# A change to a kernel

A Trainium2 kernel in raw Bass. Each change is traced through the code before it is run; then its result is given, and at the end why.

## The inputs

From the reference program:

~~~python
kernel_name = 'mk_prb_d1_jaxref_r4_eb16c9'
_drawn_inputs = setup_inputs
def setup_inputs(seed: int=0):
    np.random.seed(seed)
    _w = jnp.asarray
    def _L0_attn_setup():
        import jax, jax.numpy as jnp
        import numpy as np
        D_MODEL = 256
        STATE_DIM = 64
        BATCH = 4
        SEQ_LEN = 1024
        key = jax.random.key(seed)
        k_u, k_B, k_C = jax.random.split(key, 3)
        u = jax.random.normal(k_u, (BATCH, SEQ_LEN, D_MODEL), dtype=jnp.float32)
        log_lambda = jnp.linspace(2.94, 4.6, STATE_DIM, dtype=jnp.float32)
        B_w = jax.random.normal(k_B, (STATE_DIM, D_MODEL), dtype=jnp.float32) / np.sqrt(D_MODEL)
        C_w = jax.random.normal(k_C, (D_MODEL, STATE_DIM), dtype=jnp.float32) / np.sqrt(STATE_DIM)
        D = jnp.ones((D_MODEL,), dtype=jnp.float32)
        return {'u': u, 'log_lambda': log_lambda, 'B_w': B_w, 'C_w': C_w, 'D': D}
    _L0_attn_in = _L0_attn_setup()
    def _L0_ffn_setup():
        import jax, jax.numpy as jnp
        import numpy as np
        B, S, D, E, F = (4, 512, 256, 8, 1024)
        MIN_CAPACITY = 4
        def _make_waff():
            g = D // E
            scale = E / D
            w = np.zeros((E, D), np.float32)
            for i in range(E):
                w[i, i * g:(i + 1) * g] = scale
            return jnp.asarray(w)
        key = jax.random.key(seed)
        ks = jax.random.split(key, 6)
        inputs = jax.random.normal(ks[0], (B, S, D), dtype=jnp.float32)
        W1 = jax.random.normal(ks[1], (E, D, F), dtype=jnp.float32) * (1.0 / np.sqrt(D))
        b1 = jnp.zeros((E, F), dtype=jnp.float32)
        W2 = jax.random.normal(ks[2], (E, F, D), dtype=jnp.float32) * (1.0 / np.sqrt(F))
        b2 = jnp.zeros((E, D), dtype=jnp.float32)
        return {'inputs': inputs, 'waff': _make_waff(), 'W1': W1, 'b1': b1, 'W2': W2, 'b2': b2, 'affinity_threshold': jnp.float32(0.5)}
    _L0_ffn_in = _L0_ffn_setup()
    _d = {'L0_attn_u': _L0_attn_in['u'], 'L0_attn_log_lambda': _L0_attn_in['log_lambda'], 'L0_attn_B_w': _L0_attn_in['B_w'], 'L0_attn_C_w': _L0_attn_in['C_w'], 'L0_attn_D': _L0_attn_in['D'], 'L0_ffn_waff': _L0_ffn_in['waff'], 'L0_ffn_W1': _L0_ffn_in['W1'], 'L0_ffn_b1': _L0_ffn_in['b1'], 'L0_ffn_W2': _L0_ffn_in['W2'], 'L0_ffn_b2': _L0_ffn_in['b2'], 'L0_ffn_affinity_threshold': _L0_ffn_in['affinity_threshold']}
    _x0 = _d['L0_attn_u']
    _d['L0_attn_u'] = jax.random.normal(jax.random.fold_in(jax.random.key(seed), 1), (16, 512, 256), dtype=_x0.dtype)
    del _x0
    return _d
def setup_inputs(seed=0):
    import zlib
    import numpy as np
    out = dict(_drawn_inputs(seed))
    spreads = {'L0_attn_D': (1.0, 0.2), 'L0_ffn_b1': (0.0, 0.302), 'L0_ffn_b2': (0.0, 0.1)}
    factors = {}
    for name, (base, spread) in spreads.items():
        noise = np.random.default_rng([zlib.crc32(name.encode()), seed]).standard_normal(out[name].shape)
        drawn = base * np.exp(spread * noise) if base else spread * noise
        out[name] = jnp.asarray(drawn.astype(out[name].dtype))
    for name, factor in factors.items():
        out[name] = (out[name] * factor).astype(out[name].dtype)
    return out
~~~

## The kernel

This version passes the check below. Parts that the changes do not touch are left out, as marked.

~~~python
import concourse.bass as bass
from concourse import mybir
from contextlib import ExitStack
F32 = mybir.dt.float32
F16 = mybir.dt.float16
I32 = mybir.dt.int32
ACT = mybir.ActivationFunctionType
ALU = mybir.AluOpType
AX = mybir.AxisListType
RMAX = bass.bass_isa.ReduceOp.max
P = 128
def moe_ssm_kernel(nc, u, log_lambda, B_w, C_w, D_w, waff, W1, b1, W2, b2, threshold, out, xn_dram, base_dram, num_dram):
    B, S, D = u.shape
    N = B_w.shape[0]
    E, _, F = W1.shape
    Q = S // P
    T = B * Q
    TOKENS = B * S
    K = D // P
    C = F // P
    W = 2 * P
    NT = TOKENS // W + E - 1
    NS = 2 * NT
    PAIRS = B // 2
    UW = K * F
    assert N == 64 and B * E == P and K * F == C * D
# ... lines 27 to 30 left out
    xn_q = xn_dram.rearrange("(b q p) d -> b p q d", p=P, q=Q)
    base_q = base_dram.rearrange("(b q p) d -> b p q d", p=P, q=Q)
# ... lines 33 to 36 left out
    with ExitStack() as ctx:
# ... lines 38 to 43 left out
        whi = sb("whi", 2 * E * UW, F16)
        wlo = sb("wlo", 2 * E * UW, F16)
        ring = sb("ring", 4 * UW)
        work = sb("work", 10 * Q * D)
        ident = sb("ident", P)
        ones = sb("ones", P)
        iota_f = sb("iota_f", P)
# ... lines 51 to 57 left out
        b1t = sb("b1t", E * C)
        lam = sb("lam", 4)
        small = sb("small", 64)
        lam_c = lam[:, 3:4]
        newt = sb("newt", 2 * Q)
        stats = sb("stats", 2 * Q * 6)
        exp_w = sb("exp_w", 2 * E, I32)
        exp_h = sb("exp_h", E, I32)
        tmp_i = sb("tmp_i", 2 * E, I32)
        wnorm = sb("wnorm", E)
        thr_bc = sb("thr_bc", 1)
        mv_s = sb("mv_s", 2 * 4 * Q)
        rstd_s = sb("rstd_s", 2 * 2 * Q)
        ve_s = sb("ve_s", 2 * 2 * Q)
        ratio_all = sb("ratio_all", T)
# ... lines 73 to 78 left out
        idx_x = sb("idx_x", 8, I32)
        idx_b = sb("idx_b", 8, I32)
        bits = sb("bits", 8, I32)
        search = sb("search", 8)
        cnt = sb("cnt", 8)
        mv = [part_(mv_s, n * 4 * Q, 4 * Q) for n in range(2)]
        rstd = [part_(rstd_s, n * 2 * Q, 2 * Q) for n in range(2)]
        ve = [part_(ve_s, n * 2 * Q, 2 * Q) for n in range(2)]
        def part(t, off, n):
            return t[:, off:off + n]
        QD = Q * D
        xb = [part(work, n * QD, QD).rearrange("p (q d) -> p q d", q=Q) for n in range(4)]
        xnb = [part(work, (4 + n) * QD, QD).rearrange("p (q d) -> p q d", q=Q) for n in range(2)]
        xnt = [part(work, (6 + n) * QD, QD).rearrange("p (k s) -> p k s", k=K) for n in range(2)]
        hs = [part(work, 8 * QD + n * S, S) for n in range(2)]
        dxn = part(work, 9 * QD, QD).rearrange("p (q d) -> p q d", q=Q)
        iota_i = part(work, 9 * QD + 3 * D, P).bitcast(I32)
        num_rows = part(work, 6 * QD, S)
        idx_all = part(work, 9 * QD + P, NS).bitcast(I32)
        mask_slot = part(work, 9 * QD + P + NS, NS)
        tile_expert = part(work, 9 * QD + P + 2 * NS, NT).bitcast(I32)
# ... lines 100 to 105 stand in the diff
        st_w = hs[1][0:E, 0:D]
        st_b1 = dxn.rearrange("p q d -> p (q d)")[0:E * C, D:D + P]
        st_b2 = hs[1][0:E, D:2 * D]
        watsq = dxn.rearrange("p q d -> p (q d)")[:, 2 * D:2 * D + K * E]
        TE = T * E
# ... lines 111 to 127 stand in the diff
        h32 = part(ring, E * D, HW)
        hpar = [part(ring, E * D + HW, HW), part(work, 12 * D, HW)]
        hhi = [x[:, 0:HW // 2].bitcast(F16) for x in hpar]
        hlo = [x[:, HW // 2:HW].bitcast(F16) for x in hpar]
        bg, og, yr = [[part(work, (2 * m + n) * 2 * D, 2 * D) for n in range(2)] for m in range(3)]
        o = E * D + 2 * HW
        xg = [part(ring, o + n * 2 * D, 2 * D) for n in range(2)]
        xhi, xlo = [[part(ring, o + 4 * D + (2 * m + n) * D, D).bitcast(F16).rearrange("p (k t) -> p k t", k=K)
# ... lines 136 to 152 left out
        CQ = C // 4
        QW = CQ * W
        ps_x = [ps_s, ps_g]
        ps_o = [ps_bu, ps_num]
        s = {n: sem(n) for n in (
# ... lines 158 to 160 left out
            "dx_ok", "base_ok", "xn_out0", "xn_out1", "base_out0", "base_out1", "base_out2", "base_out3",
            "wsum_ok", "wmax_ok", "wscale_ok", "whi_ok", "wlo_ok",
            "dve_chain", "r_pool", "b1_max", "b1_bound", "xnorm_ok", "xroot_ok", "gelu_ok", "gb_ok",
            "g_pe", "g_out", "aff_used", "aff_ok", "aff_t", "oh_ok", "tri_ok", "counts_ok", "z_ok", "exp_ok", "search",
            "key_hi_ok", "hi_found", "key_lo_ok", "lo_found", "e_ok", "tile_no_ok", "planes_ok", "inverse_ok", "idx_ok",
            "kept_ok", "kept_t", "mtok_ok", "kept_e_ok", "kept_inv", "mask_ok",
            "gx0", "gx1", "gb0", "gb1", "sc0", "sc1", "ix", "ib",
            "f_xt", "f_xhi", "f_xlo", "f_h", "f_gelu", "f_hhi", "f_hlo", "f_y", "f_yr", "f_ym", "f_o",
            "gates", "num_out0", "num_out1", "num_back", "num_t", "cleared", "r_dve2", "newton", "wchain", "ratio_c")}
        block = ctx.enter_context(nc.Block())
        x_in = [s[f"x_in{n}"] for n in range(4)]
        w_in = [s[f"w_in{n}"] for n in range(4)]
        xn_out = [s[f"xn_out{n}"] for n in range(2)]
        base_out = [s[f"base_out{n}"] for n in range(4)]
        def wait(eng, sm, v):
            if not (isinstance(v, int) and v <= 0):
# ... lines 177 to 181 left out
        def _(sp):
# ... lines 183 to 198 left out
            def rows_out(bat, n):
# ... lines 200 to 202 left out
                sp.dma_start(xn_q[bass.ds(b, 1)].rearrange("a p q d -> (a p) q d"), xnb[n % 2]).then_inc(xn_out[n % 2], 16)
            def base_rows_out(bat, n):
# ... lines 205 to 207 left out
                sp.dma_start(base_q[bass.ds(b, 1)].rearrange("a p q d -> (a p) q d"), xb[n]).then_inc(base_out[n], 16)
            def rows_in(bat, n, left):
# ... lines 210 to 212 left out
                sp.dma_start(xb[n], u_q[bass.ds(b, 1)].rearrange("a p q d -> (a p) q d")).then_inc(x_in[n], 16)
            def num_out(bat, h):
# ... lines 215 to 217 left out
                sp.dma_start(num_q[bass.ds(b, 1)].rearrange("a e s -> (a e) s"), hs[h][N:NE, :]).then_inc(s[f"num_out{h}"], 16)
            def weights_in(e, w, cut_before):
# ... lines 220 to 222 left out
                src = (w1_v if w == 0 else w2_v)[bass.ds(e_, 1)].rearrange("a p k f -> (a p) k f")
                sp.dma_start(raw[n].rearrange("p (k f) -> p k f", k=K if w == 0 else C), src).then_inc(w_in[n], 16)
            def turn(i, last=False):
                for pr in range(2):
# ... lines 227 to 233 left out
                    if last and pr == 1:
# ... lines 235 to 237 left out
                        sp.dma_start(num_rows, num_dram).then_inc(s["num_back"], 16)
# ... lines 239 to 244 left out
            with sp.Fori(1, PAIRS // 2 - 1) as i:
                turn(i)
            turn(PAIRS // 2 - 1, last=True)
        @block.gpsimd
        def _(pool):
            g = nc.gpsimd
            link_n = [0]
            def link(ins):
                link_n[0] += 1
                ins.then_inc(s["r_pool"], 1)
                pool.wait_ge(s["r_pool"], link_n[0])
            link(g.memset(ident[:], 1.0))
            link(g.affine_select(out=ident[:], in_=ident[:], compare_op=ALU.is_equal, fill=0.0, base=0,
                                 pattern=[[-1, P]], channel_multiplier=1))
            link(g.memset(ones[:], 1.0))
            link(g.iota(iota_i[:], [[1, P]], base=0, channel_multiplier=0))
            link(g.tensor_copy(iota_f[:], iota_i[:]))
            link(g.iota(iota_i[:, 0:1], [[0, 1]], base=1, channel_multiplier=1))
            g.tensor_copy(pcol[:, 0:1], iota_i[:, 0:1]).then_inc(s["consts"], 1)
            pool.wait_ge(s["consts"], 1)
            def gate(before):
                wait(pool, s["gates"], before)
                g.tensor_tensor(cnt[:, 5:6], ones[:, 0:1], ones[:, 0:1], ALU.add).then_inc(s["gates"], 1)
# ... lines 268 to 271 left out
            def turn(i, last=False):
                for pr in range(2):
                    for h in range(2):
# ... lines 275 to 278 left out
                        g.tensor_tensor(dxn, xnb[h], d_bc[:].rearrange("p (a d) -> p a d", a=1).to_broadcast([P, Q, D]),
# ... lines 280 to 288 left out
            g.partition_all_reduce(small[:, 56:64], small[:, 48:56], P, RMAX).then_inc(s["b1_bound"], 1)
# ... lines 290 to 292 left out
            with pool.Fori(1, PAIRS // 2 - 1) as i:
                turn(i)
            turn(PAIRS // 2 - 1, last=True)
            gx, gb, sc = [s["gx0"], s["gx1"]], [s["gb0"], s["gb1"]], [s["sc0"], s["sc1"]]
            for n in range(2):
                pool.wait_ge(xn_out[n], 16 * (B // 2))
            for n in range(4):
                pool.wait_ge(base_out[n], 16 * (B // 4))
# ... lines 301 to 318 stand in the diff
            def step(m, r, gate_no):
                t_out, t_base = m - 5, m - 3
                if is_tile(m):
                    wait(pool, s["f_xt"], m - 1)
                    gate(gate_no)
                    g.tensor_copy(idx_x[:, 2 * r:2 * r + 2], idx_all[:, bass.ds(m * 2, 2)]).then_inc(s["ix"], 1)
# ... lines 325 to 327 left out
                    for h in range(2):
                        g.indirect_dma_start(out=xg[r % 2][:, h * D:(h + 1) * D], out_offset=None, in_=xn_dram,
                                             in_offset=bass.IndirectOffsetOnAxis(
# ... lines 331 to 337 left out
                if isinstance(m, int) and m == 3:
                    pool.wait_ge(s["mtok_ok"], 1)
                    g.tensor_tensor(e16, e16, mtok.rearrange("p (t a) -> p t a", a=1).to_broadcast([P, T, NS]),
                                    ALU.mult).then_inc(s["kept_e_ok"], 1)
                    pool.wait_ge(s["mask_ok"], 1)
                    for p in range(2):
                        g.memset(bg[p], 0.0).then_inc(s["cleared"], 1)
                    pool.wait_ge(s["cleared"], 4)
                if is_tile(t_base):
                    g.tensor_copy(idx_b[:, 2 * rb:2 * rb + 2], idx_all[:, bass.ds(t_base * 2, 2)]).then_inc(s["ib"], 1)
                if is_tile(t_out):
                    ro = (r + 3) % 4
                    for h in range(2):
                        g.indirect_dma_start(out=out_rows,
                                             out_offset=bass.IndirectOffsetOnAxis(
# ... lines 353 to 355 left out
                if is_tile(t_base):
# ... lines 357 to 359 left out
                    for h in range(2):
                        g.indirect_dma_start(out=bg[rb % 2][:, h * D:(h + 1) * D], out_offset=None, in_=base_dram,
                                             in_offset=bass.IndirectOffsetOnAxis(
# ... lines 363 to 365 left out
            gates = B
            for m in range(8):
                gates = step(m, m % 4, gates)
            with pool.Fori(2, NT // 4) as i:
                for r in range(4):
                    step(i * 4 + r, r, i * 16 + (gates - 32 + 4 * r))
            gates += 4 * (NT // 4 * 4 - 8)
            for m in range(NT // 4 * 4, NT + 5):
                gates = step(m, m % 4, gates)
# ... lines 375 to 377 left out
        def _(act):
            a = nc.scalar
            def wload(e, w, slot):
                v = (w1_v if w == 0 else w2_v)[bass.ds(e, 1)].rearrange("a p k f -> (a p) k f")
                dst = raw[slot].rearrange("p (k f) -> p k f", k=K if w == 0 else C)
# ... lines 383 to 390 left out
            a.activation(small[:, 0:E], ps_g[:, 0:E], ACT.Sqrt).then_inc(s["act_const"], 1)
            def deviation(pair, pr):
                act.wait_ge(s["stats"], pair + 1)
                a.activation(rstd[pr], ve[pr], ACT.Sqrt).then_inc(s["std"], 1)
            def high_parts(pair, pr):
                act.wait_ge(s["wscale_ok"], pair + 1)
                for w in range(2):
                    uu = pair * 2 + w
                    a.activation(whi[:, bass.ds(uu * UW, UW)], raw[2 * pr + w], ACT.Copy,
                                 scale=scale_w[:, bass.ds(uu, 1)]).then_inc(s["whi_ok"], 1)
            def weight_sums(pair, pr, loads):
                for w in range(2):
                    n = 2 * pr + w
                    act.wait_ge(w_in[n], loads)
                    a.activation(whi[:, bass.ds((pair * 2 + w) * UW, UW)], raw[n], ACT.Abs,
                                 accum_out=wsum[:, n:n + 1]).then_inc(s["wsum_ok"], 1)
            def turn(i, first=False, last=False):
                for pr in range(2):
# ... lines 409 to 411 left out
                    for h in range(2):
                        for k in range(K):
                            m = (2 * pr + h) * K + k
                            act.wait_ge(s["xt_ok"], i * (4 * K) + (m + 1))
                            if not (first and pr == 0):
                                act.wait_ge(s["bu_ok"], i * 4 + (2 * pr + h - 1))
                            a.copy(xnt[h][:, k, :], ps_t[:, k * S:(k + 1) * S]).then_inc(s["xt_out"], 1)
                    if first and pr == 0:
# ... lines 420 to 425 stand in the diff
                            act.wait_ge(s[f"num_out{h}"], i * 32 + 16 * pr)
                        a.copy(hs[h][N:NE, :], bu_bank[h][N:NE, :]).then_inc(s["num_ok"], 1)
                    if not (last and pr == 1):
                        deviation(pair + 1, 1 - pr)
            deviation(0, 0)
            weight_sums(0, 0, 16)
            turn(0, first=True)
# ... lines 433 to 440 stand in the diff
            bias, total, above, shift = [search[:, n:n + 1] for n in range(4)]
            chain = [0]
            def then(ins):
                chain[0] += 1
# ... lines 445 to 454 left out
            act.wait_ge(s["key_hi_ok"], 1)
            find(key_hi, 14, s["hi_found"])
            act.wait_ge(s["key_lo_ok"], 1)
            find(key_hi, 16, s["lo_found"])
            def split_x(j, p):
# ... lines 460 to 462 left out
                a.activation(xhi[p].rearrange("p k t -> p (k t)"), ps_x[p][:, 0:K * W], ACT.Copy,
                             scale=XS).then_inc(s["f_xhi"], 1)
            def hidden(j):
                e = act.value_load(tile_expert[0:1, bass.ds(j, 1)], min_val=0, max_val=E - 1)
                for qt in range(4):
# ... lines 468 to 470 left out
                    for c in range(qt * CQ, (qt + 1) * CQ):
                        ins = a.activation(h32[:, c * W:(c + 1) * W], ps_h[qt][:, c % CQ * W:(c % CQ + 1) * W], ACT.Gelu,
                                           bias=b1t[:, bass.ds(e * C + c, 1)], scale=inv_in[:, bass.ds(e, 1)])
                    ins.then_inc(s["f_gelu"], 1)
            act.wait_ge(s["idx_ok"], 1)
# ... lines 476 to 486 left out
        def _(pe):
# ... lines 488 to 498 left out
            t.transpose(ps_g[:, 64:64 + E * C], st_b1, ident[0:E * C, 0:E * C]).then_inc(s["pe_const"], 1)
            t.matmul(ps_g[:, 128:128 + D], ones[0:E, :], st_b2, start=True, stop=True).then_inc(s["pe_const"], 1)
            pe.wait_ge(s["dve_const"], 1)
            for k in range(K):
                last = t.matmul(ps_g[:, 0:E], ones[:], watsq[:, k * E:(k + 1) * E], start=(k == 0), stop=(k == K - 1))
            last.then_inc(s["pe_const"], 1)
            def turn(i):
                for pr in range(2):
                    pair = i * 2 + pr
                    for h in range(2):
                        bat = i * 4 + (2 * pr + h)
                        pe.wait_ge(s["xn_ok"], bat + 1)
                        for k in range(K):
                            if not (isinstance(i, int) and i == 0 and pr == 0 and h == 0):
                                pe.wait_ge(s["xt_out"], bat * K + (k + 1 - K))
                            for q in range(Q):
                                last = t.transpose(ps_t[:, k * S + q * P:k * S + (q + 1) * P],
# ... lines 516 to 540 left out
            pe.wait_ge(s["num_back"], 16)
# ... lines 542 to 545 left out
            last.then_inc(s["num_t"], 1)
# ... lines 547 to 560 left out
            t.matmul(ps_t[:, S:S + 1], ones[:], small[:, 16:17], start=True, stop=True).then_inc(s["aff_t"], 1)
# ... lines 562 to 565 left out
            pe.wait_ge(s["tri_ok"], 1)
            t.matmul(ps_s[:, 0:TE], tri16, oh16, start=True, stop=True)
            t.matmul(ps_bu[:, 0:TE], ones16, oh16, start=True, stop=True).then_inc(s["counts_ok"], 1)
            for e in range(1, E):
                masked(e)
            for tt in range(T):
                if tt % (T // 4) == 0:
                    pe.wait_ge(s["planes_ok"], 1 + tt // (T // 4))
                    pe.wait_ge(s["tile_no_ok"], 1 + tt // (T // 4))
                last = t.matmul(ps_s[:, 0:2 * NS], lo16[:, tt, :], v16[:, :, tt, :], start=(tt == 0), stop=(tt == T - 1))
            last.then_inc(s["inverse_ok"], 1)
# ... lines 577 to 613 left out
            def down(j, p):
# ... lines 615 to 618 left out
                for h in range(2):
                    for c in range(C):
# ... lines 621 to 625 left out
                        hh = hhi[p][:, c * W + h * P:c * W + (h + 1) * P]
                        hl = hlo[p][:, c * W + h * P:c * W + (h + 1) * P]
                        t.matmul(dst, hh, wh, start=(c == 0), stop=False)
                        t.matmul(dst, hh, wl, start=False, stop=False)
                        last = t.matmul(dst, hl, wh, start=False, stop=(c == C - 1))
                last.then_inc(s["f_y"], 1)
            pe.wait_ge(s["idx_ok"], 1)
# ... lines 633 to 652 left out
        def _(dve):
            v = nc.vector
            link_n = [0]
            def link(ins):
                link_n[0] += 1
                ins.then_inc(s["dve_chain"], 1)
                dve.wait_ge(s["dve_chain"], link_n[0])
            def power_of_two(dst, src, n, exps):
                link(v.tensor_scalar(exps, src.bitcast(I32), 23, None, ALU.logical_shift_right))
                link(v.tensor_scalar(exps, exps, -1.0, 268.0, ALU.mult, ALU.add))
                link(v.tensor_scalar(exps, exps, 250.0, 4.0, ALU.min, ALU.max))
                link(v.tensor_scalar(dst.bitcast(I32), exps, 23, None, ALU.logical_shift_left))
            def stats_of(pair, nb, first, between=lambda h: None):
                pr = nb // 2
                for h in range(2):
# ... lines 668 to 672 left out
                    for q in range(Q):
                        c = (h * Q + q) * 6
                        last = v.bn_stats(stats[:, c:c + 6], xb[n][:, q, :])
                    if h == 1:
                        last.then_inc(s["r_dve2"], 1)
                    between(h)
                dve.wait_ge(s["r_dve2"], pair * 2 + 1)
                v.memset(cnt[:, 4:5], 0.0)
                for c in range(2 * Q):
                    last = v.bn_aggr(mv[pr][:, 2 * c:2 * c + 2], stats[:, c * 6:(c + 1) * 6])
                last.then_inc(s["r_dve2"], 1)
                dve.wait_ge(s["r_dve2"], pair * 2 + 2)
                v.tensor_scalar(ve[pr], mv[pr].rearrange("p (t m) -> p t m", m=2)[:, :, 1],
                                EPS, None, ALU.add).then_inc(s["stats"], 1)
            def rstd_of(pair, pr, between=lambda n: None):
                r_ = rstd[pr]
                v_ = ve[pr]
                nw = s["newton"]
                dve.wait_ge(s["std"], pair + 1)
                v.reciprocal(r_, r_).then_inc(nw, 1)
                between(0)
                dve.wait_ge(nw, pair * 5 + 1)
                v.tensor_tensor(newt[:, :], r_, r_, ALU.mult).then_inc(nw, 1)
                between(1)
                dve.wait_ge(nw, pair * 5 + 2)
                v.tensor_tensor(newt[:, :], newt[:, :], v_, ALU.mult).then_inc(nw, 1)
                between(2)
                dve.wait_ge(nw, pair * 5 + 3)
                v.tensor_scalar(newt[:, :], newt[:, :], -0.5, 1.5, ALU.mult, ALU.add).then_inc(nw, 1)
                between(3)
                dve.wait_ge(nw, pair * 5 + 4)
                v.tensor_tensor(r_, r_, newt[:, :], ALU.mult).then_inc(nw, 1)
                dve.wait_ge(nw, pair * 5 + 5)
                v.tensor_tensor(newt[:, :], mv[pr].rearrange("p (t m) -> p t m", m=2)[:, :, 1], r_,
                                ALU.mult).then_inc(s["ratio_c"], 1)
                dve.wait_ge(s["ratio_c"], pair + 1)
                v.tensor_tensor(ratio_all[:, bass.ds(pair * (2 * Q), 2 * Q)], newt[:, :], r_, ALU.mult)
            def weight_scales(pair, pr, steps=False):
                ws = s["wchain"]
                ex = exp_w[:, bass.ds(pair * 2, 2)]
                def step(n):
                    if n == 0:
                        dve.wait_ge(s["wmax_ok"], pair * 2 + 2)
                        v.tensor_scalar(ex, wmax[:, 2 * pr:2 * pr + 2].bitcast(I32), 23, None,
                                        ALU.logical_shift_right).then_inc(ws, 1)
# ... lines 718 to 723 left out
                    else:
                        v.tensor_scalar(scale_w[:, bass.ds(pair * 2, 2)].bitcast(I32), ex, 23, None,
# ... lines 726 to 730 left out
            def low_part(pair, pr, w):
                uu = pair * 2 + w
                dve.wait_ge(s["whi_ok"], uu + 1)
                v.scalar_tensor_tensor(out=wlo[:, bass.ds(uu * UW, UW)], in0=raw[2 * pr + w],
                                       scalar=scale_w[:, bass.ds(uu, 1)], in1=whi[:, bass.ds(uu * UW, UW)],
                                       op0=ALU.mult, op1=ALU.subtract).then_inc(s["wlo_ok"], 1)
            def add_y(bat, n):
                dve.wait_ge(s["y_ok"], bat + 1)
                dve.wait_ge(s["dx_ok"], bat * 2 + 2)
                xf = xb[n].rearrange("p q d -> p (q d)")
                if n % 2 == 0:
                    v.tensor_tensor(xf, ps_y[:, :], xf, ALU.add).then_inc(s["base_ok"], 1)
                else:
# ... lines 744 to 752 stand in the diff
                        if not (first and pr == 0):
                            dve.wait_ge(s["xt_ok"], (bat - 1) * K)
                            dve.wait_ge(s["dx_ok"], (bat - 2) * 2 + 1)
                            dve.wait_ge(xn_out[h], pair * 16)
                        for q in range(Q):
                            tt = h * Q + q
                            ins = v.tensor_scalar(xnb[h][:, q, :], xb[n][:, q, :], mv[pr][:, 2 * tt:2 * tt + 1],
                                                  rstd[pr][:, tt:tt + 1], ALU.subtract, ALU.mult)
# ... lines 761 to 768 stand in the diff
                                             ALU.mult, ALU.add).then_inc(s["scan_ok"], 1)
# ... lines 770 to 778 stand in the diff
                        low_part(0, 0, 0)
                        low_part(0, 0, 1)
                    for h in range(2):
                        add_y(i * 4 + (2 * pr + h), 2 * pr + h)
# ... lines 783 to 793 left out
            link(v.reciprocal(lam[:, 3:4], lam[:, 2:3]))
            dve.wait_ge(s["act_const"], 2)
            v.tensor_copy(b1t[:, :], ps_g[:, 64:64 + E * C])
            v.tensor_copy(c_bc[:, :], ps_g[:, 128:128 + D])
            link(v.tensor_scalar(small[:, 8:16], small[:, 0:8], 1e-30, None, ALU.max))
            link(v.reciprocal(small[:, 24:32], small[:, 8:16]))
            link(v.tensor_tensor(small[:, 32:40], small[:, 24:32], ps_g[:, 0:E], ALU.mult))
            link(v.tensor_tensor(small[:, 8:16], small[:, 0:8], small[:, 32:40], ALU.add))
            link(v.tensor_scalar(wnorm[:, :], small[:, 8:16], 0.5, None, ALU.mult))
            v.memset(cnt[:, 0:1], 0.0).then_inc(s["dve_const"], 1)
            dve.wait_ge(s["dve_const"], 2)
            v.tensor_reduce(small[:, 48:56], b1t[:, :].rearrange("p (e c) -> p e c", c=C), AX.X, ALU.max,
                            apply_absolute_value=True).then_inc(s["b1_max"], 1)
            rstd_of(0, 0)
            turn(0, first=True)
            with dve.Fori(1, PAIRS // 2 - 1) as i:
                turn(i)
# ... lines 811 to 834 stand in the diff
            z, cap = small[:, 19:20], small[:, 21:22]
            link(v.tensor_scalar(small[:, 18:19], ps_t[:, S:S + 1], 1.0 / (TOKENS * E), None, ALU.mult))
            v.tensor_tensor(z, small[:, 18:19], thr_bc[:, :], ALU.subtract).then_inc(s["z_ok"], 1)
            link(v.tensor_copy(a_rows, ps_t[:, 0:S]))
            link(v.tensor_scalar(eq_rows, a_rows, 0.0, 0.0, ALU.is_ge, ALU.add, accum_out=cnt[:, 2:3]))
            dve.wait_ge(s["exp_ok"], 1)
            link(v.tensor_scalar(small[:, 17:18], small[:, 20:21], 1.0, None, ALU.add))
            link(v.reciprocal(small[:, 18:19], small[:, 17:18]))
            link(v.tensor_scalar(cap, small[:, 18:19], float(S), None, ALU.mult))
            link(v.tensor_copy(tmp_i[:, 0:1], cap))
            link(v.tensor_copy(small[:, 17:18], tmp_i[:, 0:1]))
            link(v.tensor_tensor(small[:, 18:19], small[:, 17:18], cap, ALU.is_gt))
            link(v.tensor_tensor(cap, small[:, 17:18], small[:, 18:19], ALU.subtract))
            link(v.tensor_scalar(cap, cap, 4.0, float(S), ALU.max, ALU.min))
            sign, kth, kneg = small[:, 22:23], small[:, 23:24], small[:, 17:18]
            link(v.tensor_tensor(kneg, cnt[:, 2:3], cap, ALU.is_lt))
            link(v.tensor_scalar(sign, kneg, -2.0, 1.0, ALU.mult, ALU.add))
            link(v.tensor_scalar(small[:, 18:19], cap, -2.0, float(S + 1), ALU.mult, ALU.add))
            link(v.scalar_tensor_tensor(out=kth, in0=small[:, 18:19], scalar=kneg, in1=cap, op0=ALU.mult, op1=ALU.add))
            v.tensor_scalar(search[:, 3:4], kth, -2.0, float(S + 1), ALU.mult, ALU.add)
            v.memset(search[:, 0:1], -(2.0 ** 13 - 0.5))
# ... lines 856 to 864 stand in the diff
            link(v.tensor_scalar(tmp_i[:, 0:E], ew[:, :, 0], -1.0, 254.0 - 11.0, ALU.mult, ALU.add))
            link(v.tensor_scalar(tmp_i[:, 0:E], tmp_i[:, 0:E], 1.0, None, ALU.max))
            link(v.tensor_scalar(inv_in[:, :].bitcast(I32), tmp_i[:, 0:E], 23, None, ALU.logical_shift_left))
            link(v.scalar_tensor_tensor(out=small[:, 48:56], in0=inv_in[:, :], scalar=float(D) * 2.0 ** 15 * XS,
                                        in1=small[:, 56:64], op0=ALU.mult, op1=ALU.add))
            power_of_two(h_scale[:, :], small[:, 48:56], E, exp_h[:, :])
            link(v.scalar_tensor_tensor(out=tmp_i[:, 0:E], in0=ew[:, :, 1], scalar=-1.0, in1=exp_h[:, :],
                                        op0=ALU.mult, op1=ALU.subtract))
            link(v.tensor_scalar(tmp_i[:, 0:E], tmp_i[:, 0:E], 381.0, None, ALU.add))
            link(v.tensor_scalar(tmp_i[:, 0:E], tmp_i[:, 0:E], 1.0, 254.0, ALU.max, ALU.min))
            link(v.tensor_scalar(inv_out[:, :].bitcast(I32), tmp_i[:, 0:E], 23, None, ALU.logical_shift_left))
            dve.wait_ge(s["gelu_ok"], 1)
            gv = gelu_b.rearrange("p (e c) -> p e c", c=C)
            hb = h_scale[:, :].rearrange("p (e a) -> p e a", a=1).to_broadcast([P, E, C])
            link(v.tensor_tensor(gv, gv, hb, ALU.mult))
            link(v.tensor_copy(gb16[:, 0:E * C], gelu_b))
            v.tensor_tensor(gb16[:, E * C:2 * E * C], gelu_b, gb16[:, 0:E * C], ALU.subtract).then_inc(s["gb_ok"], 1)
# ... lines 882 to 885 left out
            link(v.tensor_reduce(rowmax, te(aff), AX.X, ALU.max))
            link(v.tensor_tensor(te(den), te(aff), bt_(rowmax), ALU.subtract))
            link(v.tensor_scalar(small[:, 40:48], iota_f[:, 0:E], -1.0, float(E), ALU.mult, ALU.add))
            link(v.scalar_tensor_tensor(out=te(rden), in0=te(den), scalar=NEAR, in1=be_(small[:, 40:48]),
                                        op0=ALU.is_ge, op1=ALU.mult))
            link(v.tensor_reduce(best, te(rden), AX.X, ALU.max))
# ... lines 892 to 912 stand in the diff
            link(v.tensor_tensor(pos4, pos4, oh16, ALU.mult))
            link(v.tensor_reduce(pos, te(pos4), AX.X, ALU.add))
            link(v.tensor_copy(pos_i, pos))
            v.tensor_scalar(hi_i, pos_i, 7, None, ALU.logical_shift_right)
            link(v.tensor_scalar(lo_i, pos_i, P - 1, None, ALU.bitwise_and))
            v.tensor_copy(hi_f, hi_i)
            link(v.tensor_copy(lo_f, lo_i))
            def half_tile(half):
                ts = slice(half * T // 2, (half + 1) * T // 2)
                v.tensor_tensor(e16[:, ts, :], iota_f[:, 0:NS].rearrange("p (a j) -> p a j", a=1).to_broadcast([P, T // 2, NS]),
                                hi_f[:, ts].rearrange("p (t a) -> p t a", a=1).to_broadcast([P, T // 2, NS]),
                                ALU.is_equal).then_inc(s["e_ok"], 1)
            def place(quarter):
                ts = slice(quarter * T // 4, (quarter + 1) * T // 4)
# ... lines 927 to 938 stand in the diff
            for quarter in range(4):
                place(quarter)
            tc = tcmp.rearrange("p (j e) -> p j e", e=E)
            link(v.tensor_tensor(tc, iota_f[:, 0:NT].rearrange("p (j a) -> p j a", a=1).to_broadcast([P, NT, E]),
                                 t_incl.rearrange("p (a e) -> p a e", a=1).to_broadcast([P, NT, E]), ALU.is_ge))
            te_f = mask_slot[:, 0:NT]
            link(v.tensor_reduce(te_f, tc, AX.X, ALU.add))
            link(v.tensor_scalar(te_f, te_f, float(E - 1), None, ALU.min))
            link(v.tensor_copy(tile_expert, te_f))
            dve.wait_ge(s["inverse_ok"], 1)
            iv = mask_slot
            link(v.tensor_scalar(iv, ps_s[:, 0:NS], 0.5, float(4 * TOKENS), ALU.is_lt, ALU.mult))
            link(v.tensor_tensor(iv, ps_s[:, 0:NS], iv, ALU.add))
            link(v.scalar_tensor_tensor(out=iv, in0=ps_s[:, NS:2 * NS], scalar=float(P), in1=iv, op0=ALU.mult, op1=ALU.add))
            link(v.tensor_scalar(iv, iv, -1.0, None, ALU.add))
            v.tensor_copy(idx_all, iv).then_inc(s["idx_ok"], 1)
# ... lines 955 to 959 left out
            def kept():
                dve.wait_ge(s["lo_found"], 1)
                thr = small[:, 26:27]
# ... lines 963 to 969 left out
                link(v.tensor_scalar(gt, a_rows, thr, 0.0, ALU.is_gt, ALU.add, accum_out=cnt[:, 3:4]))
                link(v.tensor_tensor(small[:, 27:28], cap, cnt[:, 3:4], ALU.subtract))
                link(v.tensor_scalar(eq_rows, a_rows, thr, None, ALU.is_equal))
                link(v.tensor_tensor_scan(a_rows, ones[:, 0:1].to_broadcast([P, S]), eq_rows, 0.0, ALU.mult, ALU.add))
                link(v.scalar_tensor_tensor(out=eq_rows, in0=a_rows, scalar=small[:, 27:28], in1=eq_rows,
                                            op0=ALU.is_le, op1=ALU.mult))
                v.tensor_tensor(eq_rows, eq_rows, gt, ALU.add).then_inc(s["kept_ok"], 1)
            def kept_half_tiles():
                dve.wait_ge(s["kept_t"], 1)
                link(v.tensor_tensor(aff, ps_num[:, 0:S], oh16, ALU.mult))
                v.tensor_reduce(mtok, te(aff), AX.X, ALU.add).then_inc(s["mtok_ok"], 1)
# ... lines 981 to 988 left out
            def x_low(j, p):
                dve.wait_ge(s["f_xhi"], j + 1)
                v.scalar_tensor_tensor(out=xlo[p].rearrange("p k t -> p (k t)"), in0=ps_x[p][:, 0:K * W], scalar=XS,
                                       in1=xhi[p].rearrange("p k t -> p (k t)"), op0=ALU.mult,
                                       op1=ALU.subtract).then_inc(s["f_xlo"], 1)
            def h_parts(j, p):
                e = dve.value_load(tile_expert[0:1, bass.ds(j, 1)], min_val=0, max_val=E - 1)
                for qt in range(4):
# ... lines 997 to 1000 left out
                    v.tensor_scalar(hhi[p][:, cs], h32[:, cs], h_scale[:, bass.ds(e, 1)], None,
                                    ALU.mult).then_inc(s["f_hhi"], 1)
                    dve.wait_ge(s["f_hhi"], j * 4 + (1 + qt))
                    v.scalar_tensor_tensor(out=hlo[p][:, cs], in0=h32[:, cs], scalar=h_scale[:, bass.ds(e, 1)],
                                           in1=hhi[p][:, cs], op0=ALU.mult, op1=ALU.subtract).then_inc(s["f_hlo"], 1)
            def result(j, p, k):
                e = dve.value_load(tile_expert[0:1, bass.ds(j, 1)], min_val=0, max_val=E - 1)
                dve.wait_ge(s["f_y"], j + 1)
                halves = [slice(h * D, (h + 1) * D) for h in range(2)]
                for hs_ in halves:
                    last = v.scalar_tensor_tensor(out=yr[p][:, hs_], in0=ps_o[p][:, hs_], scalar=inv_out[:, bass.ds(e, 1)],
                                                  in1=g_bc[:, bass.ds(e * D, D)], op0=ALU.mult, op1=ALU.subtract)
# ... lines 1013 to 1015 left out
                for h, hs_ in enumerate(halves):
                    last = v.scalar_tensor_tensor(out=yr[p][:, hs_], in0=yr[p][:, hs_],
                                                  scalar=mask_slot[:, bass.ds(j * 2 + h, 1)], in1=bg[p][:, hs_],
# ... lines 1019 to 1049 left out
def kernel(**inputs):
# ... lines 1051 to 1065 left out
    base = nc.dram_tensor("base_rows", rows, F32).ap()
# ... lines 1067 to 1070 left out
~~~

## The check

Each version is built for the chip and then run in the instruction-level simulator with its race detector on. The run must end, and the outputs must be finite and agree with the reference within bounds. A version can fail by a data race, a semaphore race, a deadlock, NaN or inf, wrong values, a read of memory that it has not written, or a refusal by the build. The simulator fills memory that was never written with NaN and refuses most reads of bytes that still belong to an earlier tile.

## Change 1, to the kernel above

~~~diff
--- before.py
+++ after.py
@@ -100,6 +100,7 @@
         gb16 = part(work, 9 * QD + P + 2 * NS + NT, E * C).bitcast(F16)
         ones16 = part(work, 9 * QD + 2 * D, P // 2).bitcast(F16)
         tri16 = part(work, 9 * QD + 2 * D + P // 2, P // 2).bitcast(F16)
+        neg16 = part(work, 9 * QD + 2 * D + P, P // 2).bitcast(F16)
         raw = [part(ring, n * UW, UW) for n in range(4)]
         st_b = dxn.rearrange("p q d -> p (q d)")[0:N, 0:D]
         st_c = hs[0][:, 0:K * 2 * N].rearrange("p (k r n) -> p k r n", k=K, r=2)
@@ -111,17 +112,18 @@
         aff, a_rows, eq_rows = [part(work, n * TE, TE) for n in range(3)]
         oh16 = part(work, 3 * TE, TE // 2).bitcast(F16)
         o = 3 * TE + TE // 2
-        (xnorm, sq0, sq1, ratio, best, rowmax, pos, hi_f, lo_f, tnum, mtok) = [part(work, o + n * T, T) for n in range(11)]
-        pos_i, hi_i, lo_i = [part(work, o + (11 + n) * T, T).bitcast(I32) for n in range(3)]
+        (best, rowmax, pos, hi_f, lo_f, tnum, mtok) = [part(work, o + n * T, T) for n in range(7)]
+        pos_i, hi_i, lo_i = [part(work, o + (7 + n) * T, T).bitcast(I32) for n in range(3)]
         o += 14 * T
         lo16 = part(work, o, T * P // 2).bitcast(F16).rearrange("p (t l) -> p t l", l=P)
         e16 = part(work, o + T * P // 2, T * NS // 2).bitcast(F16).rearrange("p (t j) -> p t j", j=NS)
         diff, cnt_e, scan_e, pos4 = [part(work, o + n * TE, TE) for n in range(4)]
-        den, rden = [part(work, 7 * QD + n * TE, TE) for n in range(2)]
+        den, rden = [part(ring, n * TE, TE) for n in range(2)]
+        xnorm, sq0, sq1, ratio = [part(ring, 2 * TE + n * T, T) for n in range(4)]
         v16 = part(ring, 4 * UW - T * NS, T * NS).bitcast(F16).rearrange("p (r t j) -> p r t j", r=2, j=NS)
         g_bc = part(ring, 0, E * D)
         tcmp = part(ring, E * D, NT * E)
-        gelu_b = part(work, 6 * QD + S, E * C)
+        gelu_b = part(ring, 2 * TE + 4 * T, E * C)
         key_hi = part(ring, E * D + NT * E, S)
         signs = part(ring, E * D + NT * E + S, S // 2).bitcast(F16)
         HW = C * W
@@ -301,18 +303,20 @@
             link(g.tensor_copy(ones16, ones[:]))
             link(g.iota(iota_i[:, 0:T], [[1, Q], [Q, B]], base=0, channel_multiplier=0))
             link(g.tensor_copy(tnum, iota_i[:, 0:T]))
-            g.affine_select(out=tri16, in_=ones16, compare_op=ALU.is_gt, fill=0.0, base=0,
-                            pattern=[[1, P]], channel_multiplier=-1).then_inc(s["tri_ok"], 1)
+            link(g.tensor_scalar(neg16, ones[:], -1.0, None, ALU.mult))
+            g.affine_select(out=tri16, in_=neg16, compare_op=ALU.is_ge, fill=0.0, base=0,
+                            pattern=[[-1, P]], channel_multiplier=1).then_inc(s["tri_ok"], 1)
             for quarter in range(4):
                 pool.wait_ge(s["e_ok"], 1 + quarter // 2)
                 ts = slice(quarter * T // 4, (quarter + 1) * T // 4)
                 g.tensor_tensor(v16[:, 1, ts, :], e16[:, ts, :],
                                 tnum[:, ts].rearrange("p (t a) -> p t a", a=1).to_broadcast([P, T // 4, NS]),
                                 ALU.mult).then_inc(s["tile_no_ok"], 1)
-            pool.wait_ge(s["idx_ok"], 1)
+            pool.wait_ge(s["inverse_ok"], 1)
             for p in range(2):
                 g.memset(xg[p], 0.0).then_inc(s["cleared"], 1)
             pool.wait_ge(s["cleared"], 2)
+            pool.wait_ge(s["idx_ok"], 1)
             bound = pool.to_reg(TOKENS - 1)
             def is_tile(j):
                 return not isinstance(j, int) or 0 <= j < NT
@@ -420,6 +424,9 @@
                         high_parts(pair, pr)
                     if not (last and pr == 1):
                         weight_sums(pair + 1, 1 - pr, i * 16 + 16 * (1 + pr))
+                    if last and pr == 1:
+                        act.wait_ge(s["xnorm_ok"], 1)
+                        a.activation(sq0, xnorm, ACT.Sqrt).then_inc(s["xroot_ok"], 1)
                     for h in range(2):
                         act.wait_ge(s["bu_ok"], i * 4 + (2 * pr + h + 1))
                         if not (first and pr == 0):
@@ -433,8 +440,6 @@
             with act.Fori(1, PAIRS // 2 - 1) as i:
                 turn(i)
             turn(PAIRS // 2 - 1, last=True)
-            act.wait_ge(s["xnorm_ok"], 1)
-            a.activation(sq0, xnorm, ACT.Sqrt).then_inc(s["xroot_ok"], 1)
             a.activation(gelu_b, b1t[:, :], ACT.Gelu).then_inc(s["gelu_ok"], 1)
             act.wait_ge(s["z_ok"], 1)
             a.activation(small[:, 20:21], small[:, 19:20], ACT.Exp, scale=-1.0).then_inc(s["exp_ok"], 1)
@@ -744,9 +749,30 @@
                     v.tensor_tensor(xf[:, 0:2 * D], ps_s[:, 0:2 * D], xf[:, 0:2 * D], ALU.add)
                     v.tensor_tensor(xf[:, 2 * D:4 * D], ps_g[:, 0:2 * D], xf[:, 2 * D:4 * D],
                                     ALU.add).then_inc(s["base_ok"], 1)
+            def te(x):
+                return x.rearrange("p (t e) -> p t e", e=E)
+            def bt_(x):
+                return x.rearrange("p (t a) -> p t a", a=1).to_broadcast([P, T, E])
+            def be_(x):
+                return x.rearrange("p (a e) -> p a e", a=1).to_broadcast([P, T, E])
+            def square_norms():
+                v.tensor_copy(xnorm.rearrange("p (q b) -> p q b", q=Q),
+                              ratio_all[:, :].rearrange("p (b q) -> p q b", q=Q)).then_inc(s["xnorm_ok"], 1)
+            def norms():
+                dve.wait_ge(s["xroot_ok"], 1)
+                link(v.tensor_scalar(sq1, sq0, 1e-30, None, ALU.max))
+                link(v.reciprocal(ratio, sq1))
+                link(v.tensor_tensor(sq1, ratio, xnorm, ALU.mult))
+                link(v.tensor_tensor(ratio, sq1, sq0, ALU.add))
+                link(v.tensor_scalar(xnorm, ratio, 0.5 * float(D) ** 0.5, None, ALU.mult))
+            def denominators():
+                link(v.tensor_tensor(te(den), bt_(xnorm), be_(wnorm[:, :]), ALU.mult))
+                link(v.tensor_scalar(den, den, 1e-9, None, ALU.add))
             def turn(i, first=False, last=False):
                 for pr in range(2):
                     pair = i * 2 + pr
+                    if last and pr == 1:
+                        square_norms()
                     for h in range(2):
                         n = 2 * pr + h
                         bat = i * 4 + n
@@ -761,8 +787,7 @@
                         ins.then_inc(s["xn_ok"], 1)
                     if not (first and pr == 0):
                         low_part(pair, pr, 0)
-                        if not (last and pr == 1):
-                            low_part(pair, pr, 1)
+                        low_part(pair, pr, 1)
                     def states(h):
                         dve.wait_ge(s["bu_ok"], i * 4 + (2 * pr + h + 1))
                         v.tensor_tensor_scan(hs[h][0:N, :], lam_c[0:N, :].to_broadcast([N, S]), bu_bank[h][0:N, :], 0.0,
@@ -770,9 +795,11 @@
                     if first and pr == 0:
                         weight_scales(0, 0)
                     if last and pr == 1:
+                        norms()
                         states(0)
+                        denominators()
                         states(1)
-                        low_part(pair, pr, 1)
+                        link(v.reciprocal(rden, den))
                     else:
                         stats_of(pair + 1, 2 * (1 - pr), i * 16 + 16 * (1 + pr), states)
                     if first and pr == 0:
@@ -811,24 +838,7 @@
             turn(PAIRS // 2 - 1, last=True)
             for n in range(2):
                 dve.wait_ge(base_out[n], 16 * (B // 4))
-            def te(x):
-                return x.rearrange("p (t e) -> p t e", e=E)
-            def bt_(x):
-                return x.rearrange("p (t a) -> p t a", a=1).to_broadcast([P, T, E])
-            def be_(x):
-                return x.rearrange("p (a e) -> p a e", a=1).to_broadcast([P, T, E])
-            v.tensor_copy(xnorm.rearrange("p (q b) -> p q b", q=Q),
-                          ratio_all[:, :].rearrange("p (b q) -> p q b", q=Q)).then_inc(s["xnorm_ok"], 1)
-            dve.wait_ge(s["xroot_ok"], 1)
-            link(v.tensor_scalar(sq1, sq0, 1e-30, None, ALU.max))
-            link(v.reciprocal(ratio, sq1))
-            link(v.tensor_tensor(sq1, ratio, xnorm, ALU.mult))
-            link(v.tensor_tensor(ratio, sq1, sq0, ALU.add))
-            link(v.tensor_scalar(xnorm, ratio, 0.5 * float(D) ** 0.5, None, ALU.mult))
-            link(v.tensor_tensor(te(den), bt_(xnorm), be_(wnorm[:, :]), ALU.mult))
-            link(v.tensor_scalar(den, den, 1e-9, None, ALU.add))
             dve.wait_ge(s["num_t"], 1)
-            link(v.reciprocal(rden, den))
             link(v.tensor_tensor(aff, ps_num[:, 0:TE], rden, ALU.mult))
             v.tensor_reduce(small[:, 16:17], aff, AX.X, ALU.add).then_inc(s["aff_ok"], 1)
             dve.wait_ge(s["aff_t"], 1)
@@ -856,9 +866,10 @@
             link(v.tensor_scalar(eq_rows, a_rows, sign, 0.0, ALU.mult, ALU.add))
             key_i = rden.bitcast(I32)
             link(v.tensor_scalar(key_i, eq_rows.bitcast(I32), 16, None, ALU.arith_shift_right))
-            link(v.tensor_copy(key_hi, key_i))
+            v.tensor_copy(key_hi, key_i).then_inc(s["key_hi_ok"], 1)
+            dve.wait_ge(s["key_hi_ok"], 1)
             link(v.tensor_scalar(key_i, eq_rows.bitcast(I32), 0xFFFF, None, ALU.bitwise_and))
-            v.tensor_copy(eq_rows, key_i).then_inc(s["key_hi_ok"], 1)
+            v.tensor_copy(eq_rows, key_i)
             low_half = eq_rows
             dve.wait_ge(s["b1_bound"], 1)
             ew = exp_w[:, :].rearrange("p (e w) -> p e w", w=2)
@@ -892,21 +903,20 @@
             v.tensor_tensor(te(oh16), be_(small[:, 40:48]), bt_(best), ALU.is_equal).then_inc(s["oh_ok"], 1)
             dve.wait_ge(s["counts_ok"], 1)
             link(v.tensor_copy(cnt_e.rearrange("p (e t) -> p t e", e=E), te(ps_bu[:, 0:TE])))
-            ce = cnt_e.rearrange("p (e t) -> p e t", e=E)
             link(v.tensor_tensor_scan(scan_e, ones[:, 0:1].to_broadcast([P, TE]), cnt_e, 0.0, ALU.mult, ALU.add))
-            link(v.tensor_tensor(scan_e, scan_e, cnt_e, ALU.subtract))
-            n_e, tiles_e, t_incl, adj = small[:, 0:8], small[:, 8:16], small[:, 24:32], small[:, 32:40]
-            link(v.tensor_reduce(n_e, ce, AX.X, ALU.add))
-            link(v.tensor_scalar(sq0, iota_f[:, 0:T], float(W), None, ALU.mult))
-            link(v.tensor_tensor(diff.rearrange("p (e t) -> p e t", e=E),
-                                 n_e.rearrange("p (e a) -> p e a", a=1).to_broadcast([P, E, T]),
-                                 sq0.rearrange("p (a t) -> p a t", a=1).to_broadcast([P, E, T]), ALU.is_gt))
-            link(v.tensor_reduce(tiles_e, diff.rearrange("p (e t) -> p e t", e=E), AX.X, ALU.add))
+            n_e, end_e, t_incl, adj = small[:, 0:8], small[:, 8:16], small[:, 24:32], small[:, 32:40]
+            tiles_e = small[:, 40:48]
+            link(v.tensor_copy(end_e, scan_e.rearrange("p (e t) -> p e t", e=E)[:, :, T - 1]))
+            v.tensor_copy(n_e[:, 0:1], end_e[:, 0:1])
+            link(v.tensor_tensor(n_e[:, 1:E], end_e[:, 1:E], end_e[:, 0:E - 1], ALU.subtract))
+            link(v.tensor_scalar(tiles_e, n_e, float(W - 1), None, ALU.add))
+            link(v.tensor_copy(tmp_i[:, 0:E], tiles_e))
+            link(v.tensor_scalar(tmp_i[:, 0:E], tmp_i[:, 0:E], W.bit_length() - 1, None, ALU.logical_shift_right))
+            link(v.tensor_copy(tiles_e, tmp_i[:, 0:E]))
             link(v.tensor_tensor_scan(t_incl, ones[:, 0:E], tiles_e, 0.0, ALU.mult, ALU.add))
             link(v.tensor_tensor(adj, t_incl, tiles_e, ALU.subtract))
-            link(v.tensor_tensor_scan(tiles_e, ones[:, 0:E], n_e, 0.0, ALU.mult, ALU.add))
-            link(v.tensor_tensor(tiles_e, tiles_e, n_e, ALU.subtract))
-            link(v.scalar_tensor_tensor(out=adj, in0=adj, scalar=float(W), in1=tiles_e, op0=ALU.mult, op1=ALU.subtract))
+            link(v.tensor_tensor(end_e, end_e, n_e, ALU.subtract))
+            link(v.scalar_tensor_tensor(out=adj, in0=adj, scalar=float(W), in1=end_e, op0=ALU.mult, op1=ALU.subtract))
             link(v.tensor_tensor(scan_e.rearrange("p (e t) -> p e t", e=E), scan_e.rearrange("p (e t) -> p e t", e=E),
                                  adj.rearrange("p (e a) -> p e a", a=1).to_broadcast([P, E, T]), ALU.add))
             link(v.tensor_tensor(te(pos4), te(ps_s[:, 0:TE]), scan_e.rearrange("p (e t) -> p t e", e=E), ALU.add))
@@ -927,12 +937,12 @@
                 v.tensor_tensor(lo16[:, ts, :], iota_f[:, :].rearrange("p (a l) -> p a l", a=1).to_broadcast([P, T // 4, P]),
                                 lo_f[:, ts].rearrange("p (t a) -> p t a", a=1).to_broadcast([P, T // 4, P]),
                                 ALU.is_equal).then_inc(s["planes_ok"], 1)
-            half_tile(0)
             dve.wait_ge(s["hi_found"], 1)
             v.tensor_scalar(search[:, 4:5], search[:, 0:1], -1.0, None, ALU.mult)
             link(v.tensor_scalar(key_hi, key_hi, search[:, 0:1], 2.0 ** 17, ALU.add, ALU.mult))
             v.memset(search[:, 0:1], -(2.0 ** 15 - 0.5))
             v.tensor_tensor(key_hi, key_hi, low_half, ALU.add).then_inc(s["key_lo_ok"], 1)
+            half_tile(0)
             half_tile(1)
             dve.wait_ge(s["e_ok"], 2)
             link(v.tensor_scalar(v16[:, 0], e16, pcol[:, 0:1], None, ALU.mult))
~~~

### Trace

**1. The hunks, in order.** The sizes are P=128, S=512, D=256, E=8, B=16, Q=4, T=64, TE=512, W=256, NT=39, NS=78, PAIRS=8, UW=2048 and QD=1024.
- Layout: adds `neg16`; moves `den`, `rden`, `xnorm`, `sq0`, `sq1`, `ratio` and `gelu_b` from `work` to `ring`; packs the T-wide buffers tighter.
- Pool: `tri16` is built from `neg16`; the `xg` memsets wait on `inverse_ok`, then Pool waits on `idx_ok`.
- ACT: the `Sqrt` of `xnorm` moves into the last turn, pr=1.
- DVE: `square_norms`, `norms`, `denominators` and the `rden` reciprocal move into the last turn, pr=1; `low_part(pair, pr, 1)` becomes unconditional.
- DVE: `key_hi_ok` is incremented earlier.
- DVE: `scan_e` stays inclusive; tile counts come from a shift; `tiles_e` moves to `small[:, 40:48]`.
- DVE: `half_tile(0)` moves behind `key_lo_ok`.

**2. Layout in `work`.** `ones16` is 9728..9792, `tri16` 9792..9856, `neg16` 9856..9920, and `iota_i` starts at 9984. `gb16` is 9539..9603. Nothing overlaps. The seven T-wide buffers take 1792..2240 and the three integer ones 2240..2432, below `lo16` at 2688. This closes.

**3. Layout in `ring`.** `den` is 0..512, `rden` 512..1024, `xnorm` 1024, `sq0` 1088, `sq1` 1152, `ratio` 1216 and `gelu_b` 1280..1344. All of it lies in `raw[0]` (0..2048). Does anything still use `raw[0]` in pair 7? Pair 7 uses `raw[2]` and `raw[3]`. `raw[0]` held pair 6: ACT read it in `high_parts`, and DVE waits `whi_ok` before its `low_part` reads. `square_norms` follows these on DVE with many semaphore waits between (the `r_dve2` and `newton` chains). ACT's `sq0` write comes behind `xnorm_ok`. The reuse of pair 6's bytes closes.

`g_bc` (0..2048) now covers all these buffers. Its writer is in lines left out, so whether it comes after the last read of `rden` and `gelu_b` cannot be settled. Nothing printed shows a fault there.

**4. `tri16`.** The old value was 1 where j > p, so the matmul gave the count of p < j. The new predicate is p - j >= 0, which keeps -1 and fills 0 elsewhere. The product is -(count of p >= j), that is the exclusive prefix minus the column total. The old `scan_e` had `cnt_e` subtracted and the new one does not. Inclusive scan minus column total plus prefix gives the same sum. The small integers are exact in fp16. `neg16` is linked before it is read, and both operands are in SBUF, so Pool may touch them. This closes.

**5. Tile counts.** `end_e` is the running total at t = T-1. `n_e[0]` is `end_e[0]`, and the others are differences. (n + 255) >> 8 with `W.bit_length() - 1 = 8` is the ceiling: n=0 gives 0, n=1 gives 1, n=256 gives 1, n=257 gives 2. `adj` becomes 256 times the exclusive tiles minus the exclusive count, as before. Is the unlinked `v.tensor_copy(n_e[:, 0:1], end_e[:, 0:1])` safe? Its reader comes after a link on the following DVE instruction. The Trainium skill's VectorE page says one intervening DVE op, or the semaphore, removes the stale read. `small[:, 40:48]` was last read for `oh16`, and the `counts_ok` wait stands behind that. `tmp_i` is free by earlier links. This closes.

**6. Pool's earlier memset.** `xg` is ring 6144..7168, inside `v16` (3200..8192). `inverse_ok` is raised by PE's last matmul that reads `v16`. `idx_all` is still read only after `idx_ok`. `cleared` reaches 2 as before. This closes.

**7. `key_hi_ok`.** The increment now sits on the write of `key_hi`. DVE waits on it before `key_i` is overwritten, so the copy's read has finished. ACT's printed call is `find(key_hi, 14, ...)`, whose body is left out. `eq_rows` is written unlinked, then read as `low_half` only after many links. `half_tile(0)` still precedes `half_tile(1)`, and Pool's `e_ok` wait only lengthens. This closes.

**8. Waiting cycles in the last turn.** DVE increments `xnorm_ok` at the start of pr=1. ACT waits for it after the `xt_ok` copies, `high_parts(7)`, and no further weight sums. DVE reaches `norms()` after raising `xn_ok` for both batches and running both `low_part` calls, whose `whi_ok` of 15 and 16 ACT gives before the `Sqrt`. ACT needs nothing from DVE after that point to raise `xroot_ok`. There is no cycle. `link` is called only outside the `Fori` body, so the chain count stays exact.

**9. `square_norms` against `ratio_all`.** Who wrote the last columns, and is that write finished? `rstd_of` ends with
`v.tensor_tensor(ratio_all[:, bass.ds(pair * (2 * Q), 2 * Q)], newt[:, :], r_, ALU.mult)`,
which has no `then_inc`. For pair 7 it writes `ratio_all[:, 56:64]`. The reader is
`v.tensor_copy(xnorm..., ratio_all[:, :]...)`,
covering all 64 columns, with no wait in front of it.

Before the change, all of pair 7's turn lay between them: `xt_ok`, `xn_out`, `whi_ok`, `bu_ok` and `y_ok` waits, the normalisations and scans, then the `base_out` waits. The later completions covered the silent write.

**10. Where `rstd_of(7, 1)` stands.** It needs `std`, which ACT raises from `stats`, which `stats_of(7, ...)` raises in pair 6's turn. It must also precede pair 7's normalisation, which reads `rstd[1]`. The printed body of the turn runs `stats_of`, the `first` case, then `add_y` for both batches, with no call of `rstd_of` among them. The call therefore falls in the left-out lines directly after `add_y`. `between(0)` to `between(3)` in it match the four steps of `weight_scales(..., steps=True)`, so the scales run inside it, before the `ratio_all` write.

The sequence across the boundary is then: wait `ratio_c` 8, write `ratio_all[:, 56:64]`, start pr=1, `square_norms` reads `ratio_all`. The `ratio_c` wait covers `newt`, not the write after it. A left-out wait after `rstd_of` could break this, but none is printed.

**11. Is queue order enough?** The Trainium skill's VectorE page says the DRAIN does not make a same-engine read-after-write safe: with no semaphore between two consecutive DVE ops, the tail of the written tile was read stale. Here the eight last-written columns are read by the very next instruction. This code guards its other back-to-back dependences with waited increments, such as `link`, `nw` or `ratio_c`. This one has nothing, so the suspicion stands.

**12. Remaining DVE moves.** `norms()` links each step after `xroot_ok`. `denominators()` links twice, and `rden` is linked before `aff` is formed. `low_part(7, 1, 1)` reads `raw[3]`, outside the new buffers.

**13. Weighing.** The arithmetic, the reuse of `raw[0]` and the semaphore counts hold. The first fault to be met is the unsynchronised read of `ratio_all[:, 56:64]` in `square_norms`, on every schedule if nothing separates it from `rstd_of`. The `g_bc` overlap is only an open point. The forecast is a data race on `ratio_all`, with the left-out lines after `add_y` as the main uncertainty.

Verdict before the run: it fails with a data race (chance of passing: 29 in 100).

### Result

The version failed with a data race.

~~~text
RaceCondition: Single-core race (core 0)
READ(ratio_all) without proper synchronization with prior op WRITE(ratio_all) which is DVE instruction #352, but this READ is only synchronized with DVE instructions through #351.
Prior Instruction I-5496 : DVE TensorTensor wait:S[ratio_c]>=8 out=[dt.float32@ratio_all_set+56:[[64, 128], [1, 8]]] in=[dt.float32@newt_set:[[8, 128], [1, 8]], dt.float32@rstd_s_set+8:[[16, 128], [1, 8]]] op=AluOpType.mult 
Current Instruction I-5497 : DVE TensorCopy out=[dt.float32@ring_set+1024:[[8192, 128], [1, 64]]] in=[dt.float32@ratio_all_set:[[64, 128], [1, 4], [4, 16]]]  update:S[xnorm_ok]++1
~~~

## Trying a fix

Step 9 found this fault. I-5496 (#352) is pair 7's silent write of `ratio_all` 56..64 after `ratio_c` >= 8; I-5497 in `square_norms` reads all 64 columns, ordered only through #351. The write itself needs an increment, and its reader a wait for it.

~~~diff
--- before.py
+++ after.py
@@ -711,6 +711,7 @@
                 v.tensor_tensor(newt[:, :], mv[pr].rearrange("p (t m) -> p t m", m=2)[:, :, 1], r_,
                                 ALU.mult).then_inc(s["ratio_c"], 1)
-                dve.wait_ge(s["ratio_c"], pair + 1)
-                v.tensor_tensor(ratio_all[:, bass.ds(pair * (2 * Q), 2 * Q)], newt[:, :], r_, ALU.mult)
+                dve.wait_ge(s["ratio_c"], pair * 2 + 1)
+                v.tensor_tensor(ratio_all[:, bass.ds(pair * (2 * Q), 2 * Q)], newt[:, :], r_,
+                                ALU.mult).then_inc(s["ratio_c"], 1)
             def weight_scales(pair, pr, steps=False):
                 ws = s["wchain"]
@@ -757,4 +758,5 @@
                 return x.rearrange("p (a e) -> p a e", a=1).to_broadcast([P, T, E])
             def square_norms():
+                dve.wait_ge(s["ratio_c"], 2 * PAIRS)
                 v.tensor_copy(xnorm.rearrange("p (q b) -> p q b", q=Q),
                               ratio_all[:, :].rearrange("p (b q) -> p q b", q=Q)).then_inc(s["xnorm_ok"], 1)
~~~

Each of the eight pairs now raises `ratio_c` twice. The inner wait is 2*pair+1, 15 for pair 7, and `square_norms` waits for 16, which includes the last write. That write needs nothing from the reader, so no cycle arises. The new risk is a left-out user of `ratio_c` with the old count; a later fault hidden by this stop, such as in the reuse of `ring`, is the larger one. A pass is likely. Chance of passing: 80 in 100.

The patched version passed the check.

The pass confirms that counting the `ratio_all` writes closes the reported race, and the check met no fault from a left-out line that uses `ratio_c`; the patched version was not run on a chip. The patch cures the fault: sixteen increments complete only with pair 7's write. It gives up no part of the change, and holds DVE only until a write whose result the copy needs.

## Why change 1 failed

The deciding rule is on the Trainium skill's VectorE page: the DRAIN does not make a same-engine read-after-write safe, and a `tensor_copy` of a tail just written was measured stale on trn2. A chip could therefore take stale ratios into the norms; this kernel was not run on one.

The silent write also stands in the passing kernel. There the last half turn's waits, which rest on later DVE completions, lay between write and read.

The trace in hindsight. Steps 9 to 11 decided it, and they hold.

Step 10 placed the `rstd_of` call in left-out lines after `add_y`, and put `weight_scales` inside it. The message confirms that the `ratio_all` write directly precedes the copy with no wait between; the place of `weight_scales` stays a guess.

Step 3's open point on the writer of `g_bc` is settled for the check only: the patched version keeps that layout and passes. The same pass supports the sums in steps 4 and 5 and the absence of a cycle in step 8, though no run tested those hunks alone.

To carry over. When a change moves a read up its own DVE queue, find the last writer of those bytes and check that its completion, or that of a later compute instruction in the same queue, is waited for before the read, or that an explicit drain stands between them. A writer with no increment may have been covered only by the work that used to lie between.
